# A change to a kernel

A Trainium2 kernel in raw Bass. Each change is traced through the code before it is run; then its result is given, and at the end why.

## The inputs

From the reference program:

~~~python
kernel_name = 'mk_adj_resnorm_d2_adj_r2_02f29c'
~~~

The reference program's inputs, by name, type and shape:

~~~text
x: float32 [4096, 256]
adj: float32 [4096, 4096]
L0_gnn_W: float32 [256, 256]
L0_gnn_b: float32 [256]
L1_gnn_ptr: int32 [33]
L1_gnn_Wq: float32 [256, 256]
L1_gnn_bq: float32 [256]
L1_gnn_Wk: float32 [256, 256]
L1_gnn_bk: float32 [256]
L1_gnn_Wv: float32 [256, 256]
L1_gnn_bv: float32 [256]
~~~

## The kernel

This version passes the check below. Parts that the changes do not touch are left out, as marked.

~~~python
import concourse.bass as bass
from concourse import mybir
from contextlib import ExitStack
def gnn_then_graph_attention(nc, x, adj, W0, b0, ptr, Wq, bq, Wk, bk, Wv, bv, out):
    F32, F32R, BF16, I32 = mybir.dt.float32, mybir.dt.float32r, mybir.dt.bfloat16, mybir.dt.int32
    ALU, ACT, AX = mybir.AluOpType, mybir.ActivationFunctionType, mybir.AxisListType
    P = 128
    N, F = x.shape
    NPTR = ptr.shape[0]
    GRAPH = 2048 // (NPTR - 1)
    KT = F // P
    RT = N // P
    ST = 8
    NS = RT // ST
    CW = 512
    NC = N // CW
    JT = CW // P
    SLOTS = 4
    DT = (NPTR - 1) * GRAPH // P
    DN = N - DT * P
# ... lines 21 to 23 left out
    SCALE = float(F) ** -0.5
    EPS = 1e-5
    OUTSIDE = 1e30
# ... lines 27 to 29 left out
    x_tiles = x.rearrange("(t p) f -> p t f", p=P)
# ... lines 31 to 38 left out
    def outside_count(s, n):
        return sum(has_outside(a, b) for a in range(NS) for b in range(NC) if (a, b) <= (s, n))
    ctx = ExitStack()
    with ctx:
        def sem(name):
            return ctx.enter_context(nc.semaphore(name))
        def tensors(stack):
            return lambda name, shape, dt: stack.enter_context(nc.sbuf_tensor(name, shape, dt))
        sb = tensors(ctx)
        y = sb("y", [P, RT, F], F32)
        ident = sb("ident", [P, P], F32)
        identb = sb("identb", [P, P], BF16)
        zerob = sb("zerob", [P, CW], BF16)
        degp = sb("degp", [P, RT, NS], F32)
        deg = sb("deg", [P, RT], F32)
        rdeg = sb("rdeg", [P, RT], F32)
        least = sb("least", [P, RT, NC], F32)
        zpart = sb("zpart", [P, RT, NC], F32)
        ebias = sb("ebias", [P, SLOTS, ST], F32)
        g_hi = sb("g_hi", [P, KT, F], F32R)
        g_lo = sb("g_lo", [P, KT, F], F32R)
        wv_hi = sb("wv_hi", [P, KT, F + 2], F32R)
        wv_lo = sb("wv_lo", [P, KT, F + 2], F32R)
# ... lines 62 to 67 stand in the diff
        sb1 = tensors(layer1)
        hid = sb1("hid", [P, RT, 2 * F], F32R)
        adjb = sb1("adjb", [P, SLOTS, ST, CW], F32)
        anat = sb1("anat", [P, 2, ST, CW], BF16)
        at = sb1("at", [P, JT, ST * P], F32R)
        layer1.close()
        early = ExitStack()
# ... lines 75 to 87 stand in the diff
        bq_in, bk_in, bb_in = vecs[:, 0:2], vecs[:, 2:4], vecs[:, 4:6]
        ptr_f, ptr_d = vecs[0:NPTR, 6:7], vecs[0:NPTR, 7:8]
# ... lines 90 to 95 stand in the diff
        xd_lo = sbr("xd_lo", [P, KT, DN], F32R)
        vd = sbr("vd", [P, DN // P, 2 * F], F32R)
        td_hi = sbr("td_hi", [P, KT, 2 * P], F32R)
        td_lo = sbr("td_lo", [P, KT, 2 * P], F32R)
        res = sbr("res", [P, 4, F], F32)
        fin = sbr("fin", [P, 4, F], F32)
        ts_hi = sbr("ts_hi", [P, KT, 2 * P], F32R)
        ts_lo = sbr("ts_lo", [P, KT, 2 * P], F32R)
        xs_again = sbr("xs_again", [P, DT, F], F32)
        adjd = sbr("adjd", [P, 2, DN], F32)
        ptd_hi = sbr("ptd_hi", [P, 2, CW], F32R)
        ptd_lo = sbr("ptd_lo", [P, 2, CW], F32R)
        sadj = sbr("sadj", [P, 2, P], F32)
# ... lines 109 to 120 stand in the diff
        vs_lo = sbr("vs_lo", [P, 2, F], F32R)
        sp_ = sbr("sp_", [P, 2, P], F32)
        pts_hi = sbr("pts_hi", [P, 2 * P], F32R)
        pts_lo = sbr("pts_lo", [P, 2 * P], F32R)
        rs = sbr("rs", [P, 2, F], F32)
        a_fill = sbr("a_fill", [P, 4096 - 4 * KT * P - 4 * F - 2 * P - 4 * P - 2 * F], F32)
# ... lines 127 to 172 left out
        x_loaded = [sem(f"x_loaded{q}") for q in range(4)]
        w0_loaded = sem("w0_loaded")
        w0_hi_ready = sem("w0_hi_ready")
        w0_split = sem("w0_split")
        xt_done = sem("xt_done")
        xt_hi_ready = sem("xt_hi_ready")
        xt_lo_ready = sem("xt_lo_ready")
        hid_done = sem("hid_done")
        hsum_ready = sem("hsum_ready")
        hid_hi_ready = sem("hid_hi_ready")
        hid_lo_ready = sem("hid_lo_ready")
        slot_loaded = [sem(f"slot_loaded{q}") for q in range(SLOTS)]
        a_ready = sem("a_ready")
        a_used = sem("a_used")
        t_done = sem("t_done")
        at_ready = [sem(f"at_ready{j}") for j in range(JT)]
        mm_done = sem("mm_done")
        acc_free = sem("acc_free")
# ... lines 191 to 193 left out
        deg_ready = sem("deg_ready")
# ... lines 195 to 227 left out
        weights_loaded = sem("weights_loaded")
        ones_ready = sem("ones_ready")
        weights_sums = sem("weights_sums")
        weights_products = sem("weights_products")
        weights_hi = sem("weights_hi")
        weights_split = sem("weights_split")
        ptr_step = sem("ptr_step")
        ptr_far = sem("ptr_far")
        branch_ready = sem("branch_ready")
        outside_cleared = sem("outside_cleared")
        masked = sem("masked")
        least_ready = sem("least_ready")
        ebias_ready = sem("ebias_ready")
        outside_done = sem("outside_done")
        again_loaded = sem("again_loaded")
        small_again_loaded = sem("small_again_loaded")
        consts_ready = sem("consts_ready")
        cross_ready = sem("cross_ready")
        d_res = sem("d_res")
# ... lines 247 to 253 stand in the diff
        vd_ps = sem("vd_ps")
        vd_hi_ready = sem("vd_hi_ready")
        vd_lo_ready = sem("vd_lo_ready")
# ... lines 257 to 309 left out
        def hid_bank(g, q):
            return 4 + 2 * (g % 2) + q // 2, (q % 2) * F
# ... lines 312 to 316 left out
        def small_stat(name, u=None):
            at_ = 32 + 2 * ("mx", "t", "m", "bias", "dm", "out", "zs", "z", "rz").index(name)
            return tiny[:, at_:at_ + 2] if u is None else tiny[:, at_ + u:at_ + u + 1]
        rstd_d, shift_d = tiny[:, 50:66], tiny[:, 66:82]
        rstd_s, shift_s = tiny[:, 82:84], tiny[:, 84:86]
        rstd_r, shift_r = tiny[:, 86:90], tiny[:, 90:94]
        scratch = [[tiny[:, 94 + 12 * par + 4 * q:98 + 12 * par + 4 * q] for q in range(3)] for par in range(2)]
# ... lines 324 to 332 stand in the diff
                sp.dma_start(bq_in, bq.rearrange("(k p) -> p k", p=P)).then_inc(weights_loaded, 16)
# ... lines 334 to 341 stand in the diff
                    if k >= SLOTS:
                        before = divmod(k - SLOTS, NC)
                        sp.wait_ge(a_ready, k - SLOTS + 1)
                        if has_outside(*before):
                            sp.wait_ge(outside_done, outside_count(*before))
                    if k == SLOTS - 1:
                        sp.wait_ge(weights_split, 2)
                        sp.wait_ge(branch_ready, 1)
                    sp.dma_start(adjb[:, n % SLOTS], adj_chunks[BLOCKS[s], column_chunk(s, n)]).then_inc(slot_loaded[n % SLOTS], 16)
            sp.wait_ge(branch_ready, 1)
# ... lines 352 to 358 stand in the diff
                sp.dma_start(xs_again[:], x_tiles[:, 0:DT, :]).then_inc(small_again_loaded, 16)
                sp.wait_ge(outside_done, outside_all)
                def load_dense(i, e):
                    sp.dma_start(adjd[:, e, :], adj_rows[i + DT, :, DT * P:N]).then_inc(adjd_loaded[e], 16)
# ... lines 363 to 388 left out
            with sp.Else():
                sp.wait_ge(mm_done, JT * NC * NS)
                sp.dma_start(xre[:], x_tiles).then_inc(xre_loaded, 16)
# ... lines 392 to 398 left out
                sp.dma_start(gbv[:, 0:F], bv[None, :].to_broadcast((P, F))).then_inc(g_loaded, 16)
                sp.dma_start(ptri[0:NPTR, :], ptr[:, None]).then_inc(g_loaded, 16)
# ... lines 401 to 408 left out
        def _(pool):
            nc.gpsimd.memset(ident[:], 0.0).then_inc(ident_zeroed, 1)
            nc.gpsimd.memset(zerob[:], 0.0).then_inc(ident_zeroed, 1)
            nc.gpsimd.memset(ones_in, 1.0).then_inc(ones_ready, 1)
            nc.gpsimd.iota(ptr_want, pattern=[[0, 1]], base=0, channel_multiplier=GRAPH).then_inc(ones_ready, 1)
            pool.wait_ge(ident_zeroed, 2)
            nc.gpsimd.affine_select(out=ident[:], in_=ident[:], compare_op=ALU.not_equal, fill=1.0, base=0,
# ... lines 416 to 421 stand in the diff
                    for h in range(2):
                        rows, w = slice(h * GRAPH, (h + 1) * GRAPH), adjb[h * GRAPH:(h + 1) * GRAPH, n]
                        for q in range(JT):
                            last = nc.gpsimd.memset(w[:, JT * n + q, q * P + h * GRAPH:q * P + (h + 1) * GRAPH], OUTSIDE)
                    last.then_inc(masked, 1)
# ... lines 427 to 441 stand in the diff
                    step = [6 * group]
                    def link(ins):
# ... lines 444 to 457 left out
                    tt(shift, mean, rstd, ALU.mult).then_inc(ready, 1)
                def mask_small(m):
# ... lines 460 to 462 left out
                    nc.gpsimd.tensor_tensor(sadjm[:], sadj[:], cross[:], ALU.add).then_inc(sadj_masked, 1)
                for g in range(DG):
# ... lines 465 to 470 stand in the diff
                nc.gpsimd.memset(fin[:, 0, 0:1], 0.0).then_inc(normed, 4)
                nc.gpsimd.memset(fin[:, 1, 0:1], 0.0).then_inc(fin_free, 1)
                def results_std(m, group, par):
                    pool.wait_ge(bn_ready, 4 * m + 4)
                    reciprocal_std(group, par, 4, bn[:, 18:22, :], rstd_r, shift_r, rstd_ready)
# ... lines 476 to 487 left out
            with pool.Else():
                pool.wait_ge(xn_ready, RT)
                nc.gpsimd.memset(ones[:], 1.0).then_inc(g_ones, 1)
                nc.gpsimd.iota(iota[0:NPTR, :], pattern=[[1, N]], base=0, channel_multiplier=0).then_inc(g_iota, 1)
        @block.tensor
        def _(pe):
# ... lines 494 to 501 left out
            def transpose_x(g):
                if g % 2 == 0:
                    pe.wait_ge(x_loaded[g // 2], 16)
                if g >= 2:
                    pe.wait_ge(xt_lo_ready, 2 * (g - 1))
                for k in range(KT):
                    for q in range(4):
                        last = nc.tensor.transpose(ps[:, 2 * (g % 2) + k, q * P:(q + 1) * P],
                                                   y[:, 4 * g + q, k * P:(k + 1) * P], ident[:])
                    last.then_inc(xt_done, 1)
            def hidden(g):
                if g == 0:
# ... lines 514 to 520 stand in the diff
                            lambda xt, k: xt[:, g % 2, k, q * P:(q + 1) * P],
                            lambda w, k: w[:, k, :]).then_inc(hid_done, 1)
# ... lines 523 to 557 stand in the diff
                    last = nc.tensor.transpose(ps[:, 4 + j, :].bitcast(BF16)[:, t * P:(t + 1) * P],
                                               anat[:, par, t, j * P:(j + 1) * P], identb[:])
                last.then_inc(t_done, 1)
            def products(k, c, j):
                pe.wait_ge(at_ready[j], k + 1)
                for t in range(ST):
# ... lines 564 to 572 left out
            def chunk(s, n, par, ahead=True):
                for j in range(JT):
                    products(NC * s + n, column_chunk(s, n), j)
                    if ahead:
# ... lines 577 to 583 stand in the diff
                    chunk(s, n + 1, 1)
                pe.wait_ge(acc_free, 4 * (s + 1))
                clear_sums()
            with pe.Fori(0, NC - 2, 2) as n:
                chunk(NS - 1, n, 0)
                chunk(NS - 1, n + 1, 1)
            chunk(NS - 1, NC - 2, 0)
            chunk(NS - 1, NC - 1, 1, ahead=False)
# ... lines 592 to 600 stand in the diff
                        for q in range(4):
                            last = nc.tensor.transpose(ps[:, 4 + 2 * (g % 2) + k, q * P:(q + 1) * P],
                                                       y[:, DT + 4 * g + q, k * P:(k + 1) * P], ident[:])
# ... lines 604 to 618 left out
                def dense_scores(m, e, first):
                    pe.wait_ge(t_lo, m + 1)
                    for c in range(DC):
# ... lines 622 to 628 left out
                        if first and not e:
                            pe.wait_ge(vd_free, DT - 3 + c)
# ... lines 631 to 684 left out
                def small_pv(m):
                    pe.wait_ge(spt_lo, m + 1)
                    for u in range(2):
                        cols = slice(u * P, (u + 1) * P)
# ... lines 689 to 706 left out
                def body(m, first=False, last=False):
# ... lines 708 to 719 left out
                            pe.wait_ge(res_s, 2 * m)
                        dense_t(m + 1)
# ... lines 722 to 730 stand in the diff
                transpose_dense(3)
                dense_value(2)
# ... lines 733 to 742 left out
            with pe.Else():
# ... lines 744 to 747 left out
                pe.wait_ge(acc_free, 4 * NS)
# ... lines 749 to 788 left out
                with pe.Fori(0, RT) as i:
# ... lines 790 to 802 left out
                    for c in range(NC):
                        for q in range(JT):
                            j = JT * c + q
                            last = nc.tensor.transpose(ps[:, c, q * P:(q + 1) * P], sc[:, j * P:(j + 1) * P], ident[:])
# ... lines 807 to 809 left out
                        last = nc.tensor.matmul(ps[:, 0, 0:F], pT[:, j, :], v[:, j, 0:F], start=(j == 0), stop=(j == RT - 1))
                    last.then_inc(g_o_ps, 1)
# ... lines 812 to 818 stand in the diff
                for k in range(KT):
                    act.wait_ge(xt_done, 2 * g + k + 1)
                    if g >= 2:
# ... lines 822 to 838 stand in the diff
                if k >= 1:
                    act.wait_ge(mm_done, JT * (k - 1) + j + 1)
                nc.scalar.activation(at[:, j, :], ps[:, 4 + j, :].bitcast(BF16), ACT.Copy,
                                     accum_out=degp[:, JT * column_chunk(s, n) + j, s:s + 1]).then_inc(at_ready[j], 1)
            def outside(s, n, tiles):
                if not has_outside(s, n):
                    return
                if tiles[0] == 0:
                    act.wait_ge(ebias_ready, outside_count(s, n))
                for t in tiles:
                    row = ST * BLOCKS[s] + t
                    w = adjb[:, n % SLOTS, t, :]
                    last = nc.scalar.activation(w, w, ACT.Exp, scale=2 * NEG,
                                                bias=ebias[:, n % SLOTS, t:t + 1], accum_out=zpart[:, row, n:n + 1])
                if tiles[-1] == ST - 1:
                    last.then_inc(outside_done, 1)
            def take_sums(s):
                act.wait_ge(mm_done, JT * NC * (s + 1))
                row = ST * BLOCKS[s]
                for b in (0, 2):
                    nc.scalar.copy(y[:, row + 2 * b:row + 2 * b + 2, :],
                                   ps[:, b, :].rearrange("p (t f) -> p t f", f=F)).then_inc(acc_free, 1)
            act.wait_ge(hid_done, RT)
# ... lines 862 to 876 left out
            with act.If(flag == 0):
                def normalise_dense(g):
                    act.wait_ge(d_rstd, g + 1)
                    for q in range(4):
                        t = 4 * g + q
                        nc.scalar.activation(y[:, DT + t, :], y[:, DT + t, :], ACT.Identity, scale=rstd_d[:, t:t + 1],
                                             bias=shift_d[:, t:t + 1]).then_inc(d_x, 1)
                def split_dense(g):
                    for k in range(KT):
                        act.wait_ge(xd_ps, 2 * g + k + 1)
                        nc.scalar.copy(xd_hi[:, k, g * CW:(g + 1) * CW], ps[:, 4 + 2 * (g % 2) + k, :]).then_inc(xd_hi_ready, 1)
# ... lines 888 to 901 left out
                def exp_dense(i, e, c):
                    if c == 0:
                        act.wait_ge(max_step, 3 * i + 3)
                    cols = scd[:, e, c * CW:(c + 1) * CW]
# ... lines 906 to 944 left out
                def body(m, first=False, last=False):
# ... lines 946 to 950 left out
                    nc.scalar.copy(xst_hi[:], ps[:, 0, :].rearrange("p (k w) -> p k w", k=KT)).then_inc(xst_hi_ready, 1)
# ... lines 952 to 969 left out
                    exp_outside(2 * m + 1, 1)
                    pt_split(2 * m, 2)
# ... lines 972 to 986 stand in the diff
                split_dense(3)
                value_dense(2)
# ... lines 989 to 998 left out
            with act.Else():
# ... lines 1000 to 1009 left out
                nc.scalar.mul(gbv[:, F:F + 1], ps[:, 4, 4:5], SCALE).then_inc(g_wsb, 1)
                for g in range(RT // 4):
                    for k in range(KT):
                        act.wait_ge(g_xt_ps, 2 * g + k + 1)
                        nc.scalar.copy(xT[:, k, g * CW:(g + 1) * CW], ps[:, k, :]).then_inc(g_xt, 1)
                with act.Fori(0, RT) as i:
# ... lines 1016 to 1021 left out
                    for c in range(NC):
                        act.wait_ge(g_pt_ps, NC * i + c + 1)
                        nc.scalar.copy(pT[:, JT * c:JT * (c + 1), :], ps[:, c, :].rearrange("p (t w) -> p t w", w=P)).then_inc(g_pt, 1)
                    act.wait_ge(g_var, i + 1)
                    nc.scalar.activation(stat[:, 5:6], stat[:, 4:5], ACT.Sqrt).then_inc(g_std, 1)
# ... lines 1027 to 1033 stand in the diff
                    if g >= 2:
# ... lines 1035 to 1081 stand in the diff
            def outside(s, n):
                if not has_outside(s, n):
                    return
                if BLOCKS[s] < 2 and n < 2:
                    dve.wait_ge(masked, 2 * (s - BLOCKS.index(0)) + n + 1)
                rows = slice(ST * BLOCKS[s], ST * (BLOCKS[s] + 1))
                nc.vector.tensor_reduce(least[:, rows, n], adjb[:, n % SLOTS], AX.X, ALU.min).then_inc(least_ready, 1)
                dve.wait_ge(least_ready, outside_count(s, n))
                nc.vector.tensor_scalar(ebias[:, n % SLOTS, :], least[:, rows, n], -2 * NEG, None, ALU.mult).then_inc(ebias_ready, 1)
            def evacuate(s, n):
                k, j = NC * s + n, JT - 1
                dve.wait_ge(t_done, JT * k + j + 1)
                if k >= 1:
                    dve.wait_ge(mm_done, JT * (k - 1) + j + 1)
                nc.vector.tensor_scalar(at[:, j, :], ps[:, 4 + j, :].bitcast(BF16), 1.0, None, ALU.mult, ALU.add,
                                        accum_out=degp[:, JT * column_chunk(s, n) + j, s:s + 1]).then_inc(at_ready[j], 1)
            def take_sums(s):
                dve.wait_ge(mm_done, JT * NC * (s + 1))
                row = ST * BLOCKS[s]
# ... lines 1101 to 1107 stand in the diff
                    k = NC * s + n
                    if k >= 2:
# ... lines 1110 to 1125 stand in the diff
                stt, tt, ts = nc.vector.scalar_tensor_tensor, nc.vector.tensor_tensor, nc.vector.tensor_scalar
                def dense_residual(g):
                    for q in range(4):
                        t = DT + 4 * g + q
                        stt(y[:, t, :], y[:, t, :], rdeg[:, t:t + 1], again[:, 4 * g + q, :], ALU.mult, ALU.add).then_inc(d_res, 1)
                    for q in range(4):
# ... lines 1132 to 1137 stand in the diff
                        cols = slice(g * CW, (g + 1) * CW)
                        tt(xd_lo[:, k, cols], ps[:, 4 + 2 * (g % 2) + k, :], xd_hi[:, k, cols].bitcast(F32),
                           ALU.subtract).then_inc(xd_lo_ready, 1)
                def value_dense(g):
                    for q in range(4):
# ... lines 1143 to 1145 left out
                        tt(cd[:, t:t + 1], ps[:, q, F:F + 1], bqbk[:], ALU.add).then_inc(vd_free, 1)
# ... lines 1147 to 1152 left out
                def make_scores(i, e, m, between=None):
                    dve.wait_ge(adjd_loaded[e], 16 * m + 16)
                    for c in range(DC):
                        cols = slice(c * CW, (c + 1) * CW)
# ... lines 1157 to 1165 left out
                    nc.vector.reduce_max(dense_stat(e, "mx"), dense_stat(e, "mx4"), AX.X).then_inc(max_step, 1)
                    dve.wait_ge(max_step, 3 * i + 1)
                    ts(dense_stat(e, "m"), dense_stat(e, "mx"), c_i, mout[:, bass.ds(i + DT, 1)], ALU.add, ALU.max).then_inc(max_step, 1)
# ... lines 1169 to 1237 left out
                def finish_small(m):
# ... lines 1239 to 1246 left out
                    for u in range(2):
                        stt(res[:, 2 + u, :], bvs[:], small_stat("zs", u), ps[:, 7, u * F:(u + 1) * F], ALU.mult, ALU.add).then_inc(res_s, 1)
                    dve.wait_ge(sz_step, 3 * m + 3)
                    dve.wait_ge(xs_kept, 2 * m + 2)
                    for u in range(2):
                        dve.wait_ge(res_s, 2 * m + u + 1)
                        stt(res[:, 2 + u, :], res[:, 2 + u, :], small_stat("rz", u), y[:, 2 * m + u, :], ALU.mult, ALU.add).then_inc(so_step, 1)
                def body(m, first=False, last=False):
# ... lines 1255 to 1275 left out
                    if not last:
                        small_residual(m + 1)
                    split_pt(2 * m, 3)
# ... lines 1279 to 1298 stand in the diff
                value_dense(1)
                split_dense(3)
                dve.wait_ge(mout_exp, 1)
                tt(zpart[:], zpart[:], least[:], ALU.mult).then_inc(mout_step, 1)
                dve.wait_ge(mout_step, 4)
                nc.vector.reduce_sum(zout, zpart[:], AX.X).then_inc(mout_step, 1)
# ... lines 1305 to 1307 left out
                dve.wait_ge(vd_free, DT)
# ... lines 1309 to 1315 left out
                    split_pt(2 * PAIRS - 1, c)
                finish_dense(2 * PAIRS - 1, 1)
# ... lines 1318 to 1323 stand in the diff
                with dve.Fori(0, RT) as t:
                    nc.vector.scalar_tensor_tensor(y[:, t, :], y[:, t, :], rdeg[:, bass.ds(t, 1)], xre[:, t, :],
                                                   ALU.mult, ALU.add).then_inc(y_raw, 1)
# ... lines 1327 to 1332 left out
                nc.vector.tensor_tensor(mean, bst[:, :, 1], bst[:, :, 4], ALU.add).then_inc(ln, 1)
# ... lines 1334 to 1336 left out
                nc.vector.scalar_tensor_tensor(d, d, 0.25, d, ALU.mult, ALU.mult).then_inc(ln, 1)
                dve.wait_ge(ln, 2)
                nc.vector.tensor_tensor(var, d, m2, ALU.add).then_inc(ln, 1)
                dve.wait_ge(std_ready, 1)
                nc.vector.reciprocal(rsd, sd).then_inc(ln, 1)
                dve.wait_ge(ln, 4)
                nc.vector.tensor_tensor(rsd, rsd, var, ALU.mult).then_inc(ln, 1)
                dve.wait_ge(ln, 5)
                nc.vector.tensor_tensor(rsd, rsd, sd, ALU.add).then_inc(ln, 1)
                dve.wait_ge(ln, 6)
                nc.vector.tensor_scalar(rsd, rsd, 0.5, None, ALU.mult).then_inc(ln, 1)
                dve.wait_ge(ln, 7)
                nc.vector.reciprocal(rsd, rsd).then_inc(ln, 1)
                dve.wait_ge(ln, 8)
                with dve.Fori(0, RT) as t:
                    nc.vector.tensor_scalar(y[:, t, :], y[:, t, :], lnt[:, 4, bass.ds(t, 1)], lnt[:, 5, bass.ds(t, 1)],
                                            ALU.subtract, ALU.mult).then_inc(xn_ready, 1)
# ... lines 1354 to 1376 left out
                with dve.Fori(0, RT) as i:
# ... lines 1378 to 1384 left out
                    for c in range(NC):
                        cols = slice(c * CW, (c + 1) * CW)
# ... lines 1387 to 1425 left out
~~~

## The check

Each version is built for the chip and then run in the instruction-level simulator with its race detector on. The run must end, and the outputs must be finite and agree with the reference within bounds. A version can fail by a data race, a semaphore race, a deadlock, NaN or inf, wrong values, a read of memory that it has not written, or a refusal by the build. The simulator fills memory that was never written with NaN and refuses most reads of bytes that still belong to an earlier tile.

## Change 1, to the kernel above

~~~diff
--- before.py
+++ after.py
@@ -62,6 +62,11 @@
         gv = sb("gv", [P, KT], F32)
         bqbk = sb("bqbk", [P, 1], F32)
         bvs = sb("bvs", [P, F], F32)
+        bn = sb("bn", [P, 16 + 2 + 4, 6], F32)
+        tiny = sb("tiny", [P, 128], F32)
+        rowc = sb("rowc", [P, 128], F32)
+        consts = sb("consts", [P, 5, 4], F32)
+        settled = sb("settled", [P, 4], F32)
         irregular = sb("irregular", [1, 1], I32)
         ps = ctx.enter_context(nc.psum_tensor("ps", [P, 8, 512], F32))
         layer1 = ExitStack()
@@ -75,13 +80,12 @@
         sbe = tensors(early)
         sbe("hid_", [P, RT, 2 * F], F32R)
         sbe("adjb_", [P, SLOTS, ST, CW], F32)
+        sbe("anat_", [P, ST, CW], BF16)
+        hsum = sbe("hsum", [P, 4, F], F32)
+        w0_hi = sbe("w0_hi", [P, KT, F], F32R)
+        w0_lo = sbe("w0_lo", [P, KT, F], F32R)
         xT_hi = sbe("xT_hi", [P, 2, KT, 4 * P], F32R)
         xT_lo = sbe("xT_lo", [P, 2, KT, 4 * P], F32R)
-        hsum = sbe("hsum", [P, 4, F], F32)
-        w0f = sbe("w0f", [P, KT, F], F32)
-        w0_hi = sbe("w0_hi", [P, KT, F], F32R)
-        w0_lo = sbe("w0_lo", [P, KT, F], F32R)
-        b0b = sbe("b0b", [P, F], F32)
         early.close()
         wq_in, wk_in, wv_in = (adjb[:, 3, q, :].rearrange("p (k f) -> p k f", k=KT) for q in range(3))
         vecs = adjb[:, 3, 3, :]
@@ -90,6 +94,8 @@
         ptr_in, ptr_want = vecs[0:NPTR, 8:9].bitcast(I32), vecs[0:NPTR, 9:10].bitcast(I32)
         ones_in = adjb[:, 3, 4, 0:P]
         wcols = adjb[:, 3, 5, 0:8]
+        b0b = adjb[:, 3, 6, 0:F]
+        w0f = adjb[:, 3, 7, :].rearrange("p (k f) -> p k f", k=KT)
         regular = ExitStack()
         sbr = tensors(regular)
         xd_hi = sbr("xd_hi", [P, KT, DN], F32R)
@@ -109,12 +115,7 @@
         sadjm = sbr("sadjm", [P, 2, P], F32)
         cross = sbr("cross", [P, 2, P], F32)
         xs = sbr("xs", [P, 2, F], F32)
-        bn = sbr("bn", [P, 16 + 2 + 4, 6], F32)
-        tiny = sbr("tiny", [P, 128], F32)
-        rowc = sbr("rowc", [P, 128], F32)
-        consts = sbr("consts", [P, 5, 4], F32)
-        settled = sbr("settled", [P, 4], F32)
-        regular_fill = sbr("regular_fill", [P, (2 * ST * CW - 2 * DN - 4 * CW - 6 * P - 2 * F - 132 - 2 * 128 - 24)], F32)
+        regular_fill = sbr("regular_fill", [P, 2 * ST * CW - 2 * DN - 4 * CW - 6 * P - 2 * F], F32)
         xst_hi = sbr("xst_hi", [P, KT, 2 * P], F32R)
         xst_lo = sbr("xst_lo", [P, KT, 2 * P], F32R)
         vs_hi = sbr("vs_hi", [P, 2, F], F32R)
@@ -247,7 +248,9 @@
         d_bn = sem("d_bn")
         pool_step = sem("pool_step")
         d_rstd = sem("d_rstd")
+        d_x_first = sem("d_x_first")
         d_x = sem("d_x")
+        small_deg_ready = sem("small_deg_ready")
         xd_ps = sem("xd_ps")
         xd_hi_ready = sem("xd_hi_ready")
         xd_lo_ready = sem("xd_lo_ready")
@@ -324,9 +327,10 @@
         mout, zout, cd, cs, lowest = rowc[:, 0:RT], rowc[:, RT:2 * RT], rowc[:, 64:80], rowc[:, 80:82], rowc[:, 96:96 + RT]
         @block.sync
         def _(sp):
-            sp.dma_start(w0f[:], W0.rearrange("(k p) f -> p k f", p=P)).then_inc(w0_loaded, 16)
-            sp.dma_start(b0b[:], b0[None, :].to_broadcast((P, F))).then_inc(w0_loaded, 16)
-            sp.dma_start(y[:, 0:ST, :], x_tiles[:, 0:ST, :]).then_inc(x_loaded[0], 16)
+            sp.dma_start(w0f, W0.rearrange("(k p) f -> p k f", p=P)).then_inc(w0_loaded, 16)
+            sp.dma_start(b0b, b0[None, :].to_broadcast((P, F))).then_inc(w0_loaded, 16)
+            for q in range(4):
+                sp.dma_start(y[:, ST * q:ST * (q + 1), :], x_tiles[:, ST * q:ST * (q + 1), :]).then_inc(x_loaded[q], 16)
             for w, dram in ((wq_in, Wq), (wk_in, Wk), (wv_in, Wv)):
                 sp.dma_start(w, dram.rearrange("(k p) f -> p k f", p=P)).then_inc(weights_loaded, 16)
             with nc.allow_non_contiguous_dma("short columns"):
@@ -334,8 +338,6 @@
                 sp.dma_start(bk_in, bk.rearrange("(k p) -> p k", p=P)).then_inc(weights_loaded, 16)
                 sp.dma_start(ptr_in, ptr[:, None]).then_inc(weights_loaded, 16)
             sp.dma_start(bvs[:], bv[None, :].to_broadcast((P, F))).then_inc(weights_loaded, 16)
-            for q in range(1, 4):
-                sp.dma_start(y[:, ST * q:ST * (q + 1), :], x_tiles[:, ST * q:ST * (q + 1), :]).then_inc(x_loaded[q], 16)
             for s in range(NS):
                 for n in range(NC):
                     k = NC * s + n
@@ -352,7 +354,6 @@
             flag = sp.value_load(irregular[0:1, 0:1], min_val=0, max_val=1)
             with sp.If(flag == 0):
                 outside_all = outside_count(NS - 1, NC - 1)
-                sp.wait_ge(a_ready, NC * NS)
                 sp.wait_ge(outside_done, outside_all - 3)
                 sp.dma_start(again, x_tiles[:, DT:RT, :]).then_inc(again_loaded, 16)
                 sp.wait_ge(outside_done, outside_all - 2)
@@ -416,6 +417,11 @@
                                     pattern=[[-1, P]], channel_multiplier=1).then_inc(ident_ready, 1)
             nc.gpsimd.memset(least[:], OUTSIDE).then_inc(outside_cleared, 1)
             nc.gpsimd.memset(zpart[:], 0.0).then_inc(outside_cleared, 1)
+            for q, value in enumerate((float(F // 4) ** 0.5, F * EPS, float(F) ** 0.5, -0.5)):
+                last = nc.gpsimd.memset(consts[:, q, :], value)
+            last.then_inc(consts_ready, 1)
+            pool.wait_ge(slot_loaded[0], 16)
+            nc.gpsimd.tensor_scalar(anat[:, 0], adjb[:, 0], 0.0, 1.0, ALU.is_equal, ALU.is_lt).then_inc(a_ready, 1)
             for s in (BLOCKS.index(0), BLOCKS.index(1)):
                 for n in range(2):
                     pool.wait_ge(a_ready, NC * s + n + 1)
@@ -427,15 +433,7 @@
             pool.wait_ge(branch_ready, 1)
             flag = pool.value_load(irregular[0:1, 0:1], min_val=0, max_val=1)
             with pool.If(flag == 0):
-                pool.wait_ge(a_ready, NC * NS)
-                pool.wait_ge(outside_done, outside_count(NS - 1, NC - 1))
-                for q, value in enumerate((float(F // 4) ** 0.5, F * EPS, float(F) ** 0.5, -0.5)):
-                    nc.gpsimd.memset(consts[:, q, :], value)
-                nc.gpsimd.memset(cross[:], 0.0).then_inc(consts_ready, 1)
                 pool.wait_ge(consts_ready, 1)
-                nc.gpsimd.memset(cross[0:GRAPH, :, GRAPH:P], -OUTSIDE)
-                nc.gpsimd.memset(cross[GRAPH:P, :, 0:GRAPH], -OUTSIDE).then_inc(cross_ready, 1)
-                pool.wait_ge(cross_ready, 1)
                 half_d, f_eps, root_f, minus_half = (consts[:, q, :] for q in range(4))
                 def reciprocal_std(group, par, n, stats, rstd, shift, ready):
                     d, v, mean = (q[:, 0:n] for q in scratch[par])
@@ -465,6 +463,12 @@
                     pool.wait_ge(d_bn, 4 * g + 4)
                     reciprocal_std(g, g % 2, 4, bn[:, 4 * g:4 * g + 4, :], rstd_d[:, 4 * g:4 * g + 4],
                                    shift_d[:, 4 * g:4 * g + 4], d_rstd)
+                pool.wait_ge(outside_done, outside_count(NS - 1, NC - 1))
+                nc.gpsimd.memset(cross[:], 0.0).then_inc(cross_ready, 1)
+                pool.wait_ge(cross_ready, 1)
+                nc.gpsimd.memset(cross[0:GRAPH, :, GRAPH:P], -OUTSIDE)
+                nc.gpsimd.memset(cross[GRAPH:P, :, 0:GRAPH], -OUTSIDE).then_inc(cross_ready, 1)
+                pool.wait_ge(cross_ready, 2)
                 pool.wait_ge(rs_bn, 2)
                 reciprocal_std(DG, 0, 2, bn[:, 16:18, :], rstd_s, shift_s, rs_rstd)
                 mask_small(0)
@@ -514,7 +518,7 @@
                     pe.wait_ge(w0_split, 2)
                 pe.wait_ge(xt_lo_ready, 2 * (g + 1))
                 if g >= 2:
-                    pe.wait_ge(hsum_ready, 4 * (g - 1))
+                    pe.wait_ge(hsum_ready, 2 * (g - 1))
                 for q in range(4):
                     bank, col = hid_bank(g, q)
                     product(ps[:, bank, col:col + F], hi_lo_passes(((xT_hi, xT_lo), (w0_hi, w0_lo))),
@@ -523,35 +527,33 @@
             def weights():
                 pe.wait_ge(weights_loaded, 16 * 7)
                 pe.wait_ge(ones_ready, 2)
+                pe.wait_ge(xt_lo_ready, KT * RT // 4)
                 pe.wait_ge(weights_products, 1)
                 for m in range(KT):
                     cols = slice(m * P, (m + 1) * P)
                     for k in range(KT):
-                        nc.tensor.matmul(ps[:, 6, m * F:(m + 1) * F], wq_in[:, k, cols], wk_in[:, k, :],
+                        nc.tensor.matmul(ps[:, 0, m * F:(m + 1) * F], wq_in[:, k, cols], wk_in[:, k, :],
                                          start=(k == 0), stop=(k == KT - 1))
                     for k in range(KT):
-                        nc.tensor.transpose(ps[:, 7, m * F + k * P:m * F + (k + 1) * P], wv_in[:, k, cols], ident[:])
+                        nc.tensor.transpose(ps[:, 1, m * F + k * P:m * F + (k + 1) * P], wv_in[:, k, cols], ident[:])
                 for m in range(KT):
                     cols = slice(m * P, (m + 1) * P)
                     for col, w, b in ((m, wk_in, bq_in), (KT + m, wq_in, bk_in)):
                         for k in range(KT):
-                            nc.tensor.matmul(ps[:, 3, col:col + 1], w[:, k, cols], b[:, k:k + 1],
+                            nc.tensor.matmul(ps[:, 2, col:col + 1], w[:, k, cols], b[:, k:k + 1],
                                              start=(k == 0), stop=(k == KT - 1))
                 for k in range(KT):
-                    nc.tensor.matmul(ps[:, 3, 4:5], ones_in, bb_in[:, k:k + 1], start=(k == 0), stop=(k == KT - 1))
+                    nc.tensor.matmul(ps[:, 2, 4:5], ones_in, bb_in[:, k:k + 1], start=(k == 0), stop=(k == KT - 1))
                 pe.wait_ge(ptr_far, 1)
-                nc.tensor.matmul(ps[0:1, 3, 5:6], ones_in[0:NPTR, 0:1], ptr_d, start=True, stop=True).then_inc(weights_sums, 1)
+                nc.tensor.matmul(ps[0:1, 2, 5:6], ones_in[0:NPTR, 0:1], ptr_d, start=True, stop=True).then_inc(weights_sums, 1)
             transpose_x(0)
-            weights()
             for g in range(RT // 4):
-                if g == 0:
-                    pe.wait_ge(weights_split, 2)
                 if g + 1 < RT // 4:
                     transpose_x(g + 1)
                 hidden(g)
+            weights()
             pe.wait_ge(identb_ready, 1)
-            pe.wait_ge(hsum_ready, RT)
-            pe.wait_ge(hid_lo_ready, RT)
+            pe.wait_ge(hsum_ready, RT // 2)
             def transposes(k, par, j):
                 pe.wait_ge(a_ready, k + 1)
                 for t in range(ST):
@@ -577,7 +579,9 @@
                         transposes(NC * s + n + 1, 1 - par, j)
             for j in range(JT):
                 transposes(0, 0, j)
+            pe.wait_ge(weights_split, 2)
             clear_sums()
+            pe.wait_ge(hid_lo_ready, RT // 2)
             with pe.Fori(0, NS - 1) as s:
                 with pe.Fori(0, NC, 2) as n:
                     chunk(s, n, 0)
@@ -592,9 +596,12 @@
             pe.wait_ge(branch_ready, 1)
             flag = pe.value_load(irregular[0:1, 0:1], min_val=0, max_val=1)
             with pe.If(flag == 0):
-                dense_x, dense_v = (xd_hi, xd_lo), None
+                dense_x = (xd_hi, xd_lo)
                 def transpose_dense(g):
-                    pe.wait_ge(d_x, 4 * g + 4)
+                    if g < 2:
+                        pe.wait_ge(d_x_first, 4 * g + 4)
+                    else:
+                        pe.wait_ge(d_x, 4 * g - 4)
                     for k in range(KT):
                         if g >= 2:
                             pe.wait_ge(xd_lo_ready, 2 * (g - 2) + k + 1)
@@ -722,9 +729,11 @@
                     small_scores(m)
                     attend(2 * m, 0, first=first, late=lambda: small_pt(m))
                     start_attend(2 * m + 1, 1)
-                pe.wait_ge(acc_free, 4 * NS)
+                for j in range(JT):
+                    pe.wait_ge(at_ready[j], NC * NS)
                 transpose_dense(0)
                 transpose_dense(1)
+                pe.wait_ge(acc_free, 4 * NS)
                 dense_value(0)
                 transpose_dense(2)
                 dense_value(1)
@@ -812,7 +821,7 @@
         @block.scalar
         def _(act):
             act.wait_ge(w0_loaded, 32)
-            nc.scalar.copy(w0_hi[:], w0f[:]).then_inc(w0_split, 1)
+            nc.scalar.copy(w0_hi[:], w0f).then_inc(w0_split, 1)
             act.wait_ge(ident_ready, 1)
             nc.scalar.copy(identb[:], ident[:]).then_inc(identb_ready, 1)
             def xt_hi(g):
@@ -822,17 +831,17 @@
                         act.wait_ge(hid_done, 4 * (g - 1))
                     nc.scalar.copy(xT_hi[:, g % 2, k, :], ps[:, 2 * (g % 2) + k, :]).then_inc(xt_hi_ready, 1)
             xt_hi(0)
-            act.wait_ge(weights_sums, 1)
-            nc.scalar.mul(g_hi[:], ps[:, 6, :].rearrange("p (k f) -> p k f", f=F), SCALE / 2)
-            nc.scalar.copy(wv_hi[:, :, 0:F], ps[:, 7, :].rearrange("p (k f) -> p k f", f=F))
-            nc.scalar.mul(wcols[:, 0:5], ps[:, 3, 0:5], SCALE).then_inc(weights_hi, 1)
             for g in range(RT // 4):
                 if g + 1 < RT // 4:
                     xt_hi(g + 1)
-                for q in range(4):
-                    t = 4 * g + q
-                    act.wait_ge(hsum_ready, t + 1)
-                    nc.scalar.copy(hid[:, t, 0:F], hsum[:, q, :]).then_inc(hid_hi_ready, 1)
+                for h in range(2):
+                    act.wait_ge(hsum_ready, 2 * g + h + 1)
+                    t = 4 * g + 2 * h
+                    nc.scalar.copy(hid[:, t:t + 2, 0:F], hsum[:, 2 * h:2 * h + 2, :]).then_inc(hid_hi_ready, 1)
+            act.wait_ge(weights_sums, 1)
+            nc.scalar.mul(g_hi[:], ps[:, 0, :].rearrange("p (k f) -> p k f", f=F), SCALE / 2)
+            nc.scalar.copy(wv_hi[:, :, 0:F], ps[:, 1, :].rearrange("p (k f) -> p k f", f=F))
+            nc.scalar.mul(wcols[:, 0:5], ps[:, 2, 0:5], SCALE).then_inc(weights_hi, 1)
             def evacuate(s, n, j):
                 k = NC * s + n
                 act.wait_ge(t_done, JT * k + j + 1)
@@ -972,15 +981,13 @@
                     small_exp(m)
                     pt_split(2 * m, 3)
                     small_pt_split(m)
-                normalise_dense(0)
-                normalise_dense(1)
+                split_dense(0)
                 take_sums(NS - 1)
+                split_dense(1)
+                normalise_dense(2)
+                normalise_dense(3)
                 act.wait_ge(mout_step, 3)
                 nc.scalar.activation(least[:], least[:], ACT.Exp, scale=2 * NEG).then_inc(mout_exp, 1)
-                split_dense(0)
-                normalise_dense(2)
-                split_dense(1)
-                normalise_dense(3)
                 value_dense(0)
                 split_dense(2)
                 value_dense(1)
@@ -1027,7 +1034,7 @@
         @block.vector
         def _(dve):
             dve.wait_ge(w0_split, 1)
-            nc.vector.tensor_tensor(w0_lo[:], w0f[:], w0_hi[:].bitcast(F32), ALU.subtract).then_inc(w0_split, 1)
+            nc.vector.tensor_tensor(w0_lo[:], w0f, w0_hi[:].bitcast(F32), ALU.subtract).then_inc(w0_split, 1)
             def xt_lo(g):
                 for k in range(KT):
                     dve.wait_ge(xt_hi_ready, 2 * g + k + 1)
@@ -1035,47 +1042,52 @@
                         dve.wait_ge(hid_done, 4 * (g - 1))
                     nc.vector.tensor_tensor(xT_lo[:, g % 2, k, :], ps[:, 2 * (g % 2) + k, :],
                                             xT_hi[:, g % 2, k, :].bitcast(F32), ALU.subtract).then_inc(xt_lo_ready, 1)
-            dve.wait_ge(weights_loaded, 16 * 7)
-            dve.wait_ge(ones_ready, 2)
-            nc.vector.tensor_tensor(bb_in, bq_in, bk_in, ALU.mult).then_inc(weights_products, 1)
-            nc.vector.tensor_copy(ptr_f, ptr_in).then_inc(ptr_step, 1)
-            nc.vector.tensor_copy(ptr_d, ptr_want).then_inc(ptr_step, 1)
-            dve.wait_ge(ptr_step, 2)
-            nc.vector.tensor_tensor(ptr_f, ptr_f, ptr_d, ALU.subtract).then_inc(ptr_step, 1)
-            dve.wait_ge(ptr_step, 3)
-            nc.vector.tensor_tensor(ptr_d, ptr_f, ptr_f, ALU.mult).then_inc(ptr_far, 1)
+            def weights_products_and_ptr():
+                dve.wait_ge(weights_loaded, 16 * 7)
+                dve.wait_ge(ones_ready, 2)
+                nc.vector.tensor_tensor(bb_in, bq_in, bk_in, ALU.mult).then_inc(weights_products, 1)
+                nc.vector.tensor_copy(ptr_f, ptr_in).then_inc(ptr_step, 1)
+                nc.vector.tensor_copy(ptr_d, ptr_want).then_inc(ptr_step, 1)
+                dve.wait_ge(ptr_step, 2)
+                nc.vector.tensor_tensor(ptr_f, ptr_f, ptr_d, ALU.subtract).then_inc(ptr_step, 1)
+                dve.wait_ge(ptr_step, 3)
+                nc.vector.tensor_tensor(ptr_d, ptr_f, ptr_f, ALU.mult).then_inc(ptr_far, 1)
             xt_lo(0)
+            for g in range(RT // 4):
+                if g + 1 < RT // 4:
+                    xt_lo(g + 1)
+                if g == 4:
+                    weights_products_and_ptr()
+                for h in range(2):
+                    bank, _ = hid_bank(g, 2 * h)
+                    dve.wait_ge(hid_done, 4 * g + 2 * h + 2)
+                    if g >= 1:
+                        dve.wait_ge(hid_lo_ready, 2 * g + h - 1)
+                    nc.vector.tensor_tensor(hsum[:, 2 * h:2 * h + 2, :], ps[:, bank, :].rearrange("p (t f) -> p t f", f=F),
+                                            b0b[:, None, :].to_broadcast((P, 2, F)), ALU.add).then_inc(hsum_ready, 1)
+                for h in range(2):
+                    t = 4 * g + 2 * h
+                    dve.wait_ge(hid_hi_ready, 2 * g + h + 1)
+                    nc.vector.tensor_tensor(hid[:, t:t + 2, F:2 * F], hsum[:, 2 * h:2 * h + 2, :],
+                                            hid[:, t:t + 2, 0:F].bitcast(F32), ALU.subtract).then_inc(hid_lo_ready, 1)
             dve.wait_ge(weights_hi, 1)
             for m in range(KT):
-                nc.vector.scalar_tensor_tensor(g_lo[:, m, :], ps[:, 6, m * F:(m + 1) * F], SCALE / 2,
+                nc.vector.scalar_tensor_tensor(g_lo[:, m, :], ps[:, 0, m * F:(m + 1) * F], SCALE / 2,
                                                g_hi[:, m, :].bitcast(F32), ALU.mult, ALU.subtract)
-                nc.vector.tensor_tensor(wv_lo[:, m, 0:F], ps[:, 7, m * F:(m + 1) * F], wv_hi[:, m, 0:F].bitcast(F32), ALU.subtract)
+                nc.vector.tensor_tensor(wv_lo[:, m, 0:F], ps[:, 1, m * F:(m + 1) * F], wv_hi[:, m, 0:F].bitcast(F32), ALU.subtract)
             nc.vector.memset(wv_hi[:, :, F + 1].bitcast(F32), 0.0)
             nc.vector.memset(wv_lo[:, :, F + 1].bitcast(F32), 0.0)
             nc.vector.tensor_scalar(gv[:], wcols[:, 0:KT], 0.5, None, ALU.mult)
             nc.vector.tensor_scalar(bqbk[:], wcols[:, 4:5], 1.0, None, ALU.mult)
-            nc.vector.tensor_scalar(irregular[:], ps[0:1, 3, 5:6], 1.0, None, ALU.min).then_inc(branch_ready, 1)
+            nc.vector.tensor_scalar(irregular[:], ps[0:1, 2, 5:6], 1.0, None, ALU.min).then_inc(branch_ready, 1)
             nc.vector.tensor_copy(wv_hi[:, :, F], wcols[:, KT:2 * KT]).then_inc(weights_split, 1)
             dve.wait_ge(weights_split, 1)
             nc.vector.tensor_tensor(wv_lo[:, :, F], wcols[:, KT:2 * KT], wv_hi[:, :, F].bitcast(F32), ALU.subtract).then_inc(weights_split, 1)
-            for g in range(RT // 4):
-                if g + 1 < RT // 4:
-                    xt_lo(g + 1)
-                for q in range(4):
-                    t = 4 * g + q
-                    bank, col = hid_bank(g, q)
-                    dve.wait_ge(hid_done, 4 * g + q // 2 * 2 + 2)
-                    if g >= 1:
-                        dve.wait_ge(hid_lo_ready, t - 3)
-                    nc.vector.tensor_tensor(hsum[:, q, :], ps[:, bank, col:col + F], b0b[:], ALU.add).then_inc(hsum_ready, 1)
-                for q in range(4):
-                    t = 4 * g + q
-                    dve.wait_ge(hid_hi_ready, t + 1)
-                    nc.vector.tensor_tensor(hid[:, t, F:2 * F], hsum[:, q, :], hid[:, t, 0:F].bitcast(F32),
-                                            ALU.subtract).then_inc(hid_lo_ready, 1)
             def make_a(s, n):
                 k = NC * s + n
                 dve.wait_ge(slot_loaded[n % SLOTS], 16 * (k // SLOTS + 1))
+                if k == 1:
+                    dve.wait_ge(a_ready, 1)
                 if k >= 2:
                     dve.wait_ge(t_done, JT * (k - 1))
                 nc.vector.tensor_scalar(anat[:, n % 2], adjb[:, n % SLOTS], 0.0, None, ALU.not_equal).then_inc(a_ready, 1)
@@ -1101,7 +1113,6 @@
                 for b in (1, 3):
                     nc.vector.tensor_copy(y[:, row + 2 * b:row + 2 * b + 2, :],
                                           ps[:, b, :].rearrange("p (t f) -> p t f", f=F)).then_inc(acc_free, 1)
-            dve.wait_ge(hid_done, RT)
             dve.wait_ge(outside_cleared, 2)
             for s in range(NS):
                 for n in range(NC):
@@ -1110,16 +1121,9 @@
                         evacuate(*divmod(k - 2, NC))
                     if s >= 1 and n == 2:
                         take_sums(s - 1)
-                    make_a(s, n)
+                    if k >= 1:
+                        make_a(s, n)
                     outside(s, n)
-            evacuate(NS - 1, NC - 2)
-            evacuate(NS - 1, NC - 1)
-            for j in range(JT):
-                dve.wait_ge(at_ready[j], NC * NS)
-            nc.vector.reduce_sum(deg[:], degp[:], AX.X).then_inc(deg_ready, 1)
-            dve.wait_ge(deg_ready, 1)
-            nc.vector.reciprocal(rdeg[:], deg[:]).then_inc(deg_ready, 1)
-            dve.wait_ge(deg_ready, 2)
             dve.wait_ge(branch_ready, 1)
             flag = dve.value_load(irregular[0:1, 0:1], min_val=0, max_val=1)
             with dve.If(flag == 0):
@@ -1132,6 +1136,12 @@
                         t = 4 * g + q
                         dve.wait_ge(d_res, t + 1)
                         nc.vector.bn_stats(bn[:, t, :], y[:, DT + t, :]).then_inc(d_bn, 1)
+                def normalise_dense(g):
+                    dve.wait_ge(d_rstd, g + 1)
+                    for q in range(4):
+                        t = 4 * g + q
+                        ts(y[:, DT + t, :], y[:, DT + t, :], rstd_d[:, t:t + 1], shift_d[:, t:t + 1],
+                           ALU.mult, ALU.add).then_inc(d_x_first, 1)
                 def split_dense(g):
                     for k in range(KT):
                         dve.wait_ge(xd_hi_ready, 2 * g + k + 1)
@@ -1279,20 +1289,35 @@
                     small_split_pt(m)
                     sums_dense(2 * m, 0)
                     finish_dense(2 * m, 0)
+                for j in range(JT):
+                    dve.wait_ge(at_ready[j], NC * NS - 2)
+                nc.vector.reduce_sum(deg[:, DT:RT], degp[:, DT:RT, :], AX.X).then_inc(deg_ready, 1)
+                dve.wait_ge(deg_ready, 1)
+                nc.vector.reciprocal(rdeg[:, DT:RT], deg[:, DT:RT]).then_inc(deg_ready, 1)
+                dve.wait_ge(deg_ready, 2)
                 dve.wait_ge(again_loaded, 16)
-                dve.wait_ge(consts_ready, 1)
+                evacuate(NS - 1, NC - 2)
                 dense_residual(0)
                 dense_residual(1)
+                normalise_dense(0)
+                evacuate(NS - 1, NC - 1)
+                dense_residual(2)
+                normalise_dense(1)
+                dense_residual(3)
+                split_dense(0)
+                take_sums(NS - 1)
+                split_dense(1)
                 nc.vector.tensor_reduce(lowest, least[:], AX.X, ALU.min).then_inc(mout_step, 1)
                 dve.wait_ge(mout_step, 1)
                 ts(mout, lowest, 2 * NEG, None, ALU.mult).then_inc(mout_step, 1)
                 tt(least[:], least[:], lowest[:, :, None].to_broadcast((P, RT, NC)), ALU.subtract).then_inc(mout_step, 1)
-                take_sums(NS - 1)
-                split_dense(0)
-                dense_residual(2)
-                split_dense(1)
-                dense_residual(3)
                 dve.wait_ge(acc_free, 4 * NS)
+                for j in range(JT):
+                    dve.wait_ge(at_ready[j], NC * NS)
+                nc.vector.reduce_sum(deg[:, 0:DT], degp[:, 0:DT, :], AX.X).then_inc(small_deg_ready, 1)
+                dve.wait_ge(small_deg_ready, 1)
+                nc.vector.reciprocal(rdeg[:, 0:DT], deg[:, 0:DT]).then_inc(small_deg_ready, 1)
+                dve.wait_ge(small_deg_ready, 2)
                 value_dense(0)
                 split_dense(2)
                 small_residual(0, first=True)
@@ -1318,6 +1343,14 @@
                 finish_small(PAIRS - 1)
                 results_stats(PAIRS - 1)
             with dve.Else():
+                evacuate(NS - 1, NC - 2)
+                evacuate(NS - 1, NC - 1)
+                for j in range(JT):
+                    dve.wait_ge(at_ready[j], NC * NS)
+                nc.vector.reduce_sum(deg[:], degp[:], AX.X).then_inc(deg_ready, 1)
+                dve.wait_ge(deg_ready, 1)
+                nc.vector.reciprocal(rdeg[:], deg[:]).then_inc(deg_ready, 1)
+                dve.wait_ge(deg_ready, 2)
                 take_sums(NS - 1)
                 dve.wait_ge(acc_free, 4 * NS)
                 dve.wait_ge(xre_loaded, 16)
~~~

### Trace

**Step 1: the hunks in order.**
- `bn`, `tiny`, `rowc`, `consts`, `settled` move from the `regular` overlay to permanent SBUF.
- `early` gains `anat_`. `hsum`, `w0_hi`, `w0_lo` precede `xT_hi`, `xT_lo`. `w0f` and `b0b` become views of `adjb` slot 3, rows 7 and 6.
- `regular_fill` is resized. Semaphores `d_x_first` and `small_deg_ready` are new.
- SP loads all of x before the weights, and its `a_ready` wait before `again` goes.
- Pool sets `consts` early and makes `anat[:, 0]` for k=0. `cross` is filled after the dense loop.
- PE runs `weights()` after `hidden`, in banks 0, 1, 2. Its waits become `hsum_ready` 16, `weights_split` 2, `hid_lo_ready` 16, `at_ready` 32.
- ACT copies `hid` in pairs and takes the weights later. It normalises only groups 2 and 3.
- DVE works in pairs, skips `make_a` at k=0, moves the last two evacuations into the branches, splits the degrees, and normalises groups 0 and 1.

**Step 2: SBUF space, with F=256, KT=2, N=4096, RT=32.** The permanent part, in bytes:
- y 32768, ident 512, identb 256, zerob 1024, degp 512
- deg and rdeg 256, least and zpart 2048, ebias 128
- g 4096, wv 4128, gv and bqbk 12, bvs 1024

These make 46764. The moved five add 528+512+512+80+16 = 1648, and `irregular` adds 4, giving 48416. Layer 1 is 65536+65536+16384+16384 = 163840. The total is 212256, and rounding odd sizes up to 32 adds about 160, near 212400. The Trainium skill's SBUF page gives 224 KiB less 16 KiB, which is about 212,800. This fits with about 400 bytes left. The end of the general branch's overlay is left out.

**Step 3: overlay offsets.** `anat` spans 16 KiB. In `early`, `anat_` takes the first 8 KiB, `hsum` 4, `w0_hi` 2 and `w0_lo` 2, filling `anat[:, 1]` exactly. `xT_hi` and `xT_lo` then cover `at`. In `regular`, slots 2 and 3 hold 8192 floats: 4096+2048+768+512 used, 768 fill. Positive, and `xst_hi` still begins at `anat`.

**Step 4: does Pool's early write of `anat[:, 0]` hit a live buffer?** Only the placeholder lies there. Pool waits `slot_loaded[0]` 16, and SP issues that load with no wait. `(adj == 0) < 1` is 1 exactly for nonzero entries, and both operands are in SBUF, so Pool may access them. DVE's k=1 write of `anat[:, 1]` follows `hid_done` 32 (PE reads of `w0_*`) and `hid_hi_ready` 16 (ACT reads of `hsum`). Its k=2 write waits `t_done` 4.

**Step 5: two engines now increment `a_ready`.** Pool gives 1. DVE starts at k=1 behind `dve.wait_ge(a_ready, 1)`, so the counts stay ordered to 32.

**Step 6: can `outside(0, 0)` read slot 0 unordered, with `make_a(0, 0)` and its load wait gone?** With a small block first, `masked` follows Pool's load wait. With a dense block first, it matters whether `has_outside(0, 0)` holds; that definition is left out. A dense column chunk first gives no read. No fault is established.

**Step 7: the pair loop.** At g, h the `hsum` rewrite waits `hid_lo_ready` 2g+h-1. For g=1, h=0 that is 1, the g=0, h=0 pair; for g=7, h=1 it is 14, the g=6, h=1 pair. `hid_done` 4g+2h+2 means both columns of the bank are finished, so PE no longer writes it. PE at g=2 waits `hsum_ready` 2, which is group 0 in the same banks. At g=7 it waits 12, group 5. A bank is one 512-float pair, so the reshapes agree.

**Step 8: the weights.** `xt_lo_ready` 16 frees banks 0 to 3. DVE forms the products at g=4 after seven loads, and SP holds none of them back. PE reaches `weights()` later, so there is no cycle. `clear_sums` waits `weights_split` 2, after every read of banks 0, 1, 2. `transposes(0, ...)` use banks 4 to 7 after `hsum_ready` 16.
Slot 3 still holds `b0b` and `w0f`. Its load waits `weights_split` 2, which DVE issues after all `hsum` additions; the w0 split comes earlier still.

**Step 9: could the tail deadlock?** DVE holds evacuation 30 until `again_loaded`. SP needs `outside_done` at `outside_all - 3`, that is k=28. ACT's interleaving is left out. ACT's evacuation 30 needs chunk 29, whose `at_ready[3]` DVE has already raised to 30, so nothing printed makes k=28 depend on DVE's evacuation 30. Evacuation 31 waits `mm_done` 124; chunk 30 has its input by then.
Groups 0 and 1 get `d_bn` 4 and 8 before DVE waits `d_rstd` 1 and 2. PE needs `d_x_first` 4 and 8, then `d_x` 4 and 8, and ACT raises `d_x` to exactly 8. ACT waits `d_rstd` 3 and 4 after `dense_residual` 2 and 3 were issued.

**Step 10: is the dense degree complete at `at_ready` 30?** Only k=30 and 31 are missing, which belong to the last block. They must be small column chunks. `column_chunk` is left out; the masking places chunks 2 and 3 at n=0, 1 of block 1, and a rotation would end with 0 and 1.
`dense_residual(2)` and `(3)` now precede `take_sums(NS - 1)`, so block 3 must not be last. `BLOCKS` is unseen; its `index` calls and the adjacent masks fit dense blocks first.

**Step 11: does ACT's earlier `split_dense(0)` overwrite `hid` in use?** `xd_hi` lies on `hid`. ACT waits `xd_ps`, raised by transposes issued after every product. The TensorE page says MATMULs complete in program order, so the reads are over. Banks 4 to 7 are free because PE waits all `at_ready` at 32.

**Step 12: the waits removed.** DVE's `consts_ready` wait had also ordered slot 3 after ACT's exponentials. Now `xd_hi_ready` and `acc_free` come from ACT instructions behind them in a strict FIFO, before `small_residual`. SP's `a_ready` wait is covered by `outside_done`: `ebias_ready` follows `make_a` of the same chunk on DVE. Pool's `cross` waits for all `outside_done`, and `cross_ready` 2 covers the last fills. Pool's write into `fin`, if `again` lies there, follows `d_bn` 16. `small_deg_ready` 2 covers `rdeg[:, 0:DT]`, read later.

**Step 13: weighing.** No printed line yields a fault. The riskiest new access is `xd_hi` over `hid`, closed by `act.wait_ge(xd_ps, 2 * g + k + 1)`. The remaining doubt is block and column order, and the narrow space. The forecast is a pass.

Verdict before the run: it passes the check (chance of passing: 77 in 100).

### Result

The version failed with a data race.

~~~text
RaceCondition: Single-core race (core 0)
READ(adjb) without proper synchronization with prior op WRITE(adjb) that updates slot_loaded0 to 16, but this READ only waited on slot_loaded0 >= 0. The prior op is SDMA packets on HWDGE queue of SP (qSPDynamicHW) engines 0,1,2,3,4,5,6,7,8,9,10,11,12,13,14,15 (#13 on engine 0).
Prior Instruction I-65 :  SP DMACopy out=[dt.float32@adjb_set:[[16384, 128], [512, 8], [1, 512]]] in=[dt.float32@in_adj_set+8388608:[[4096, 128], [524288, 8], [1, 512]]] queue=qSPDynamicHW mode=Copy oob_is_err=True cce_op=AluOpType.bypass single_packet=False ant_dge_precooked=True  update:S[slot_loaded0]+=16
Current Instruction I-4505 : DVE TensorReduce wait:S[outside_cleared]>=2 out=[dt.float32@least_set+128:[[256, 128], [8, 8]]] in=[dt.float32@adjb_set:[[16384, 128], [512, 8], [1, 512]]] op=AluOpType.min axis=AxisListType.X  update:S[least_ready]++1
~~~

## Trying a fix

The message says that DVE's `tensor_reduce` in `outside(0, 0)` reads `adjb` slot 0 while waiting only on `outside_cleared`, so SP's load raising `slot_loaded0` to 16 is unordered. The output offset 128 is row 16, column 0 of `least`: the first block is 2, so the `masked` wait is skipped. `if k >= 1:` before `make_a(s, n)` set this off, removing the load wait too; step 6 left it open. A second slip may sit there: if ACT's in-place `Exp` follows only `ebias_ready`, that no longer implies that Pool's read of slot 0 for `anat[:, 0]` ended. A repair must order `outside(0, 0)` behind both if the second slip holds and ACT gets no wait of its own. Waiting for `a_ready` 1 at k=0 does that; waiting for `slot_loaded[0]` 16 would order the load alone.

~~~diff
--- before.py
+++ after.py
@@ -1124,4 +1124,6 @@
                     if k >= 1:
                         make_a(s, n)
+                    else:
+                        dve.wait_ge(a_ready, 1)
                     outside(s, n)
             dve.wait_ge(branch_ready, 1)
~~~

Pool raises `a_ready` after its own wait for `slot_loaded[0]`, so the reduction follows the load, and ACT's exponentials follow Pool's read through `ebias_ready`. No printed Pool line before that point waits for DVE, so no cycle appears; the next `a_ready` increment is DVE's own, after the wait. The later wait at k=1 becomes redundant. The risk is a fault in the tail that this race hid, where block order and ACT's interleaving are left out. Chance of passing: 77 in 100.

The patched version passed the check.

The run confirms that waiting for `a_ready` 1 at k=0 removes the reported race; on a chip the patched version was not run. The patch cures it and keeps the handover to Pool, but gives up any overlap of Pool's comparison with DVE's first reduction. The second slip guesses at ACT's left-out loop: an earlier `t_done` wait there would already order the `Exp` behind Pool's read, and "A repair must order `outside(0, 0)` behind both" would then ask too much. No run tests that slip alone. In that case `slot_loaded[0]` 16 in the same place would be enough for slot 0.

## Why change 1 failed

The message shows a read that waited only for 0, and the Trainium skill's DMA page gives the rule: only the full 16 means that all data has landed. Before the change, DVE's own wait inside `make_a(0, 0)` protected the reduction after it. Pool's memsets that meet `outside_cleared` come before its load wait, so they lend no cover. On a chip a late load could give a wrong minimum; nothing printed guarantees that it has landed by then (not run).

The trace in hindsight. Step 6 asked the right question and let it go. It noticed "with `make_a(0, 0)` and its load wait gone", then closed with "No fault is established" by supposing that a dense first chunk might give no read. Step 10 then argued for dense blocks first, the very case in which `masked` gives no cover, and step 6 was not reopened.

The printed code showed that `outside(s, n)` stays unconditional at k=0 and that `dve.wait_ge(a_ready, 1)` sits at k=1, one trip late. Listing the waits inside the skipped call would have shown that, with a dense block first, no printed wait on DVE orders its read of slot 0.

Step 12 is also false at k=0: it said that `ebias_ready` follows `make_a` of the same chunk on DVE, but that chunk's comparison now runs on Pool. The patched version orders the two again through `a_ready`. Step 13's "No printed line yields a fault" falls with step 6, and so does its choice of `xd_hi` over `hid` as the riskiest new access.

To carry over. When one engine's first trip of a producer is handed to another engine, list the waits inside the skipped call and check each later access that relied on them, on the old engine and on the engines that it signals. A DMA wait on the new engine does not by itself order the old one: the old one can wait for the DMA itself or, directly or through another engine, for something that the new one signals after its wait.
